# A change to a kernel

A Trainium2 kernel in raw Bass. Each change is traced through the code before it is run; then its result is given, and at the end why.

## The inputs

From the reference program:

~~~python
kernel_name = 'mk_decoder_preln_d1_seqx_r2_2d5325'
~~~

The reference program's inputs, by name, type and shape:

~~~text
x: float32 [4, 2048, 512]
ctx_1024: float32 [4, 128, 512]
mask_BxS2_bf1: bool [4, 128]
L0_attn_qkv_w: float32 [1536, 512]
L0_attn_qkv_b: float32 [1536]
L0_attn_out_w: float32 [512, 512]
L0_attn_out_b: float32 [512]
L0_xattn_Wq: float32 [512, 512]
L0_xattn_bq: float32 [512]
L0_xattn_Wk: float32 [512, 512]
L0_xattn_bk: float32 [512]
L0_xattn_Wv: float32 [512, 512]
L0_xattn_bv: float32 [512]
L0_xattn_Wo: float32 [512, 512]
L0_xattn_bo: float32 [512]
L0_ffn_Win: float32 [512, 64]
L0_ffn_bin_: float32 [64]
L0_ffn_W1: float32 [64, 16]
L0_ffn_b1: float32 [64, 16]
L0_ffn_W2: float32 [64, 16]
L0_ffn_b2: float32 [64]
L0_ffn_Wout: float32 [64, 512]
L0_ffn_bout: float32 [512]
~~~

## The kernel

This version passes the check below. Parts that the changes do not touch are left out, as marked.

~~~python
from contextlib import ExitStack
import numpy as np
import concourse.bass as bass
from concourse import mybir
F32 = mybir.dt.float32
F32R = mybir.dt.float32r
F16 = mybir.dt.float16
U8 = mybir.dt.uint8
ALU = mybir.AluOpType
ACT = mybir.ActivationFunctionType
AX = mybir.AxisListType
P = 128
D = 512
DK = D // P
R = 4
S = 2048
H = 16
DH = D // H
C = 128
TILES = S // P
SCALE = DH ** -0.5
EPS = 1e-5
CAUSAL_FILL = -10000.0
MASK_FILL = -100000000.0
MASK_FILL_HI = -99975168.0
MASK_FILL_LO = MASK_FILL - MASK_FILL_HI
M = 64
# ... lines 28 to 33 stand in the diff
    eng.wait_ge(sem, count)
def wait_each(eng, *pairs):
    pairs = [(sem, count if isinstance(count, int) else eng.snap(count)) for sem, count in pairs]
    for sem, count in pairs:
        wait(eng, sem, count)
def bcast(ap, n):
    return ap.rearrange("p (a b) -> p a b", b=1).to_broadcast([ap.shape[0], ap.shape[1], n])
def run_steps(eng, step, last=TILES - 1):
    for j in range(last + 1):
        step(j, j % 2)
def run_self_steps(eng, step):
    for j in (-1, 0, 1, 2):
        step(j, j % 2)
    with eng.Fori(0, (TILES - 6) // 2) as i:
        step(2 * i + 3, 1)
        step(2 * i + 4, 0)
    for j in range(TILES - 3, TILES + 2):
        step(j, j % 2)
# ... lines 52 to 57 left out
TB_TURNS = [("x", 0), ("x", 1), ("x", 2), ("x", 3), ("a", 0), ("a", 1), ("a", 2), ("a", 3)]
def first_block(nc, x_in, ctx_in, mask_in, x1_dram, st_dram, w_in, b_in, scratch, keep):
    with ExitStack() as stack:
        def sb(name, shape, dt=F32):
            return stack.enter_context(nc.sbuf_tensor(name, shape, dt))
        def sem(name):
            return stack.enter_context(nc.semaphore(name))
        ident, wqkv = keep["ident"], keep["wqkv"]
        with ExitStack() as early:
            stage_w = [early.enter_context(nc.sbuf_tensor(f"stage_w{h}", [P, DK, D], F32)) for h in range(2)]
        with ExitStack() as early:
            q_first = [early.enter_context(nc.sbuf_tensor(f"q_first{h}", [P, DK, R * P], F32R)) for h in range(2)]
# ... lines 70 to 72 left out
        with ExitStack() as early:
            ahead = keep["ahead"] = {name: early.enter_context(nc.sbuf_tensor(name, shape, dt))
                                     for name, shape, dt in CROSS_SMALL}
        with ExitStack() as early:
            def sb0(name, shape, dt=F32):
                return early.enter_context(nc.sbuf_tensor(name, shape, dt))
            wk = [sb0(f"wk{h}", [P, DK, D], F32R) for h in range(2)]
            ctxT = [sb0(f"ctxT{h}", [P, DK, R * C], F32R) for h in range(2)]
            ctx = sb0("ctx", [P, R, D])
            vT = sb0("vT", [P, DK, R * C])
# ... lines 83 to 89 stand in the diff
            raw1 = sb0("raw1", [P, DK, D])
            shift = sb0("shift", [P, 3, D])
            mask8 = sb0("mask8", [P, R * C], U8)
        qk = sb("qk", [P, 2, R, D])
        xres = [sb(f"xres{p}", [P, R, D]) for p in range(2)]
        v = sb("v", [P, R, D])
        prod = sb("prod", [P, R, D])
        attn = sb("attn", [P, R, D])
        aT = [[sb(f"aT{b}_{h}", [P, DK, P], F32R) for h in range(2)] for b in range(2)]
        x = [keep["x_tile"], sb("x_tile1", [P, R, D])]
        prod_pool = sb("prod_pool", [P, 2, D])
        wout = [None, sb("wout1", [P, DK, D], F32R)]
        wout[0] = sb("wout0", [P, DK, D], F32R)
        xn = sb("xn", [P, R, D])
        xT.append([sb(f"xT1_{h}", [P, DK, R * P], F32R) for h in range(2)])
        with ExitStack() as early:
            raw = [early.enter_context(nc.sbuf_tensor("raw0", [P, DK, D], F32)), raw1, raw2]
# ... lines 107 to 110 left out
        rvs = sb("rvs", [P, DK])
        fill = sb("fill", [P, 1])
        w_first = sb("w_first", [P, 3, D])
        wv = xT[1]
        khi = ctxT[1]
        logit = sb("logit", [P, R, R, H])
        prob = sb("prob", [P, R, R, H])
        top = sb("top", [P, R, H])
        total = sb("total", [P, R, H])
        stats = sb("stats", [P, R, 6])
        mv = sb("mv", [P, R, 2])
        vare = sb("vare", [P, R])
        rstd = sb("rstd", [P, R])
        nmr = sb("nmr", [P, R])
        half = sb("half", [P, R])
        tb = [stack.enter_context(nc.psum_tensor(f"tb{i}", [P, 512], F32)) for i in range(2)]
        qb = [stack.enter_context(nc.psum_tensor(f"qb{i}", [P, 512], F32)) for i in range(4)]
        ob = [stack.enter_context(nc.psum_tensor(f"ob{i}", [P, 512], F32)) for i in range(2)]
# ... lines 129 to 142 left out
        out_psum, x1_done = sem("out_psum"), sem("x1_done")
        in_ctx, in_mask, in_bkv, in_bias = sem("in_ctx"), sem("in_mask"), sem("in_bkv"), sem("in_bias")
        in_raw = [sem(f"in_raw{i}") for i in range(STAGES)]
        zeroed, ident_ready, in_bout = sem("zeroed"), sem("ident_ready"), sem("in_bout")
        p_hi, p_lo = sem("w_hi"), sem("w_lo")
# ... lines 148 to 153 stand in the diff
        shift_ready, w_fixed, xn_raw = sem("shift_ready"), sem("w_fixed"), sem("xn_raw")
        vscale = keep["vscale"]
        k_dram, v_dram = scratch["k"], scratch["v"]
        def chunk(c):
            cols = slice(c * D, (c + 1) * D)
            return w_in["wqkv"][:, cols], wqkv[0][:, :, cols], wqkv[1][:, :, cols]
        first = [(w_in["wv"], wv[0][:, :, :], wv[1][:, :, :]), (w_in["wk"], wk[0][:, :, :], wk[1][:, :, :]),
# ... lines 161 to 168 left out
        x0m_done, x0n_done, x0_psum, x0_hi, x0_lo = (sem(f"x0_{n}") for n in ("m", "n", "psum", "hi", "lo"))
# ... lines 170 to 172 left out
        w_hi, w_lo = sem("cw_hi"), sem("cw_lo")
# ... lines 174 to 185 left out
        block = stack.enter_context(nc.Block())
        @block.sync
        def _(sp):
            def rows(j):
                return bass.ds(j * P, P) if isinstance(j, int) else bass.ds(sp.snap(j * P), P)
            def load_piece(n):
                wait(sp, p_lo, FREED[n])
                sp.dma_start(raw[SLOT[n]][:, :, :],
                             first[n][0].rearrange("(k p) n -> p k n", p=P)).then_inc(in_raw[SLOT[n]], 16)
            def store_ctx():
                sp.wait_ge(mask_rows, 1)
                sp.dma_start(scratch["mask"].rearrange("r p c -> p r c"),
                             maskfill[:, :].rearrange("p (r c) -> p r c", c=C).bitcast(F32)).then_inc(m_out, 16)
                sp.wait_ge(k_lo, DK)
                for r in range(R):
# ... lines 201 to 210 stand in the diff
            sp.dma_start(x[0][:, :, :], x_in[:, 0:P, :].rearrange("t p d -> p t d")).then_inc(x_in_sem[0], 16)
            sp.dma_start(shift[:, :, :].rearrange("p c n -> p (c n)"),
                         b_in["bqkv"].rearrange("(o n) -> o n", o=1).to_broadcast([P, 3 * D])).then_inc(in_bias, 16)
            sp.dma_start(w_first[:, :, :].rearrange("p c n -> p (c n)"),
                         w_in["wqkv"][0:1, :].to_broadcast([P, 3 * D])).then_inc(in_bias, 16)
# ... lines 216 to 218 left out
            sp.dma_start(bout[:, :], b_in["bout"].rearrange("(o n) -> o n", o=1).to_broadcast([P, D])
                         ).then_inc(in_bout, 16)
            def step(j, p):
# ... lines 222 to 226 left out
                if has(j, 2):
                    at = rows(j + 2)
                    wait_each(sp, (xn_done, R * (j + 1)), (res_done, j + 1))
                    sp.dma_start(x[p][:, :, :],
                                 x_in[:, at, :].rearrange("t p d -> p t d")).then_inc(x_in_sem[p], 16)
                if is_step(j, TILES - 1):
# ... lines 233 to 245 left out
                    for n in (2, 3):
                        for dst, part in pieces[n][0]:
                            sp.dma_start(dst, part).then_inc(in_w[n], 16)
                if is_step(j, TILES):
                    sp.wait_ge(qk_sum, R * TILES)
                    load_rows(sp, 0, scratch, ahead, keep["k_in"], keep["v_in"], 0)
                    for dst, part in small_loads(ahead, b_in):
                        sp.dma_start(dst, part).then_inc(keep["in_small"], 16)
                if has(j, -1):
                    at = rows(j - 1)
# ... lines 256 to 258 left out
                if has(j, -2):
                    at = rows(j - 2)
# ... lines 261 to 263 left out
                    sp.dma_start(st_dram[:, at, :].rearrange("t p c -> p t c"), st[p][:, :, :]).then_inc(st_out[p], 16)
            run_self_steps(sp, step)
        @block.gpsimd
        def _(pool):
            def weigh(a, t):
# ... lines 269 to 272 left out
                for s in (0, 2):
                    wait(pool, pool_step, base + s)
                    nc.gpsimd.tensor_tensor(
# ... lines 276 to 278 left out
                        ALU.mult).then_inc(pool_step, 1)
                    pool.wait_ge(pool_step, base + s + 1)
                    dst = attn[:, t, :] if s == 0 else prod_pool[:, 0, :]
# ... lines 282 to 287 left out
            def step(j, p):
# ... lines 289 to 318 left out
            def first_norm():
# ... lines 320 to 322 left out
                for i in range(R):
# ... lines 324 to 326 left out
                    nc.gpsimd.tensor_tensor(x[1][:, i, :], x[1][:, i, :], keep["st"][:, i, 1:2].to_broadcast([P, D]),
                                            ALU.mult).then_inc(x0n_done, 1)
# ... lines 329 to 344 left out
        def _(pe):
# ... lines 346 to 369 left out
            def step(j, p):
                def turn_free(n):
                    kind, t = TB_TURNS[n - 2] if n >= 2 else TB_TURNS[n + 6]
                    at = j if n >= 2 else j - 1
# ... lines 374 to 522 left out
        def _(act):
            def step(j, p):
# ... lines 525 to 532 left out
                def x_hi(t):
# ... lines 534 to 539 left out
                    bank = tb[TB_TURNS.index(("x", t)) % 2][:, :]
                    nc.scalar.activation(xT[1 - p][0][:, :, tok], bank, ACT.Copy).then_inc(xt_hi, 1)
                def take(g):
# ... lines 543 to 551 left out
                    dst = v[:, t, :] if c == 2 else qk[:, c, t, :]
# ... lines 553 to 559 left out
                def split_hi(n, k=None):
# ... lines 561 to 566 left out
                    else:
                        nc.scalar.activation(whi, staging[:, :, :], ACT.Copy).then_inc(w_hi, 1)
                if is_step(j, -1):
                    for k in range(DK):
                        act.wait_ge(trans, k + 1)
                        nc.scalar.activation(ctxT[0][:, k, :], qb[k][:, :], ACT.Copy).then_inc(t_hi, 1)
                    first_hi(0)
                    first_hi(1)
                def first_norm_hi(i):
                    act.wait_ge(x0_psum, i + 1)
                    nc.scalar.activation(xT[1][0][:, :, i * P:(i + 1) * P], qb[i][:, :], ACT.Copy).then_inc(x0_hi, 1)
                def first_queries_hi(m):
# ... lines 579 to 582 left out
                    nc.scalar.activation(q_first[0][:, m, :], qb[m][:, :], ACT.Identity,
                                         bias=keep["bq"][:, m:m + 1]).then_inc(q0_hi, 1)
                def x1_sum(t):
# ... lines 586 to 590 left out
                    nc.scalar.activation(unused[:, t, :], xres[p][:, t, :], ACT.Copy,
                                         accum_out=sum1[:, t:t + 1]).then_inc(sum1_done, 1)
                def x1_mean():
# ... lines 594 to 601 left out
                    nc.scalar.activation(st[p][:, :, 0], sum1[:, :], ACT.Copy, scale=-1.0 / D).then_inc(mean1_done, 1)
                def x1_square(t):
# ... lines 604 to 607 left out
                    nc.scalar.activation(unused[:, t, :], xres[p][:, t, :], ACT.Square, bias=st[p][:, t, 0:1],
                                         accum_out=ssq[:, t:t + 1]).then_inc(ssq_done, 1)
                def x1_variance():
# ... lines 611 to 615 left out
                    nc.scalar.activation(vare1[:, :], ssq[:, :], ACT.Copy, scale=1.0 / D, bias=EPS).then_inc(var1_done, 1)
# ... lines 617 to 651 left out
                if has(j, 1):
# ... lines 653 to 661 left out
                    nc.scalar.activation(xn[:, :, 0], xn[:, :, 0], ACT.Copy, bias=1.0).then_inc(xn_done, R)
# ... lines 663 to 671 left out
                if is_step(j, 0):
                    for m in range(DK):
                        act.wait_ge(k_masked, m + 1)
                        nc.scalar.activation(khi[:, m, :], kT[:, m, :], ACT.Copy).then_inc(k_hi, 1)
# ... lines 676 to 680 left out
                    if t < 2:
                        x1_square(t + 2)
                x1_variance()
                if is_step(j, -1):
# ... lines 685 to 691 stand in the diff
                if is_step(j, 1):
                    act.wait_ge(v_out, 16 * 2 * R)
                for t in range(R):
                    a_hi(t)
# ... lines 696 to 698 left out
                if has(j):
                    wait(act, sub_done, j + 1)
                    nc.scalar.activation(prob[:, :, :, :], prob[:, :, :, :], ACT.Exp).then_inc(exp_done, 1)
            act.dma_start(mask8[:, :], mask_in.rearrange("b c -> (b c)").rearrange("(o n) -> o n", o=1).to_broadcast([P, R * C])
                          ).then_inc(in_mask, 16)
            for i, name in enumerate(("bk", "bv")):
                act.dma_start(bkv[:, i, :], b_in[name]).then_inc(in_bkv, 16)
            act.dma_start(keep["bq"][:, :], b_in["bq"]).then_inc(in_bq, 16)
            run_self_steps(act, step)
        @block.vector
        def _(dve):
            def step(j, p):
                a = j - 1
                def score_mul(t):
# ... lines 713 to 718 left out
                    nc.vector.tensor_tensor(prod[:, 0:n, :], qk[:, 1, 0:n, :],
                                            qk[:, 0, t:t + 1, :].to_broadcast([P, n, D]), ALU.mult).then_inc(qk_mul, 1)
# ... lines 721 to 728 left out
                def stats_of(n, ahead):
                    wait_x(dve, j, p, ahead)
# ... lines 731 to 741 left out
                def shift_mean():
# ... lines 743 to 746 left out
                    nc.vector.scalar_tensor_tensor(out=nmr[:, :], in0=mv[:, :, 0], scalar=-1.0, in1=rstd[:, :],
                                                   op0=ALU.mult, op1=ALU.mult).then_inc(nmr_done, 1)
                def softmax_top():
# ... lines 750 to 756 left out
                    nc.vector.tensor_tensor(prob[:, :, :, :], logit[:, :, :, :],
                                            top[:, :, :].rearrange("p t (o h) -> p t o h", o=1)
                                            .to_broadcast([P, R, R, H]), ALU.subtract).then_inc(sub_done, 1)
                def softmax_norm():
# ... lines 761 to 766 left out
                    nc.vector.reciprocal(total[:, :, :], total[:, :, :]).then_inc(rcp_done, 1)
                    wait(dve, rcp_done, a + 1)
                    nc.vector.tensor_tensor(prob[:, :, :, :], prob[:, :, :, :],
                                            total[:, :, :].rearrange("p t (o h) -> p t o h", o=1)
                                            .to_broadcast([P, R, R, H]), ALU.mult).then_inc(prob_done, 1)
                def weigh_mul(t):
# ... lines 773 to 777 left out
                    nc.vector.tensor_tensor(prod[:, :, :].rearrange("p s (h d) -> p (s h) d", d=DH),
                                            v[:, :, :].rearrange("p s (h d) -> p (s h) d", d=DH),
                                            bcast(prob[:, t, :, :].rearrange("p s h -> p (s h)"), DH),
                                            ALU.mult).then_inc(pv_mul, 1)
# ... lines 782 to 791 left out
                def a_lo(t):
# ... lines 793 to 795 left out
                    nc.vector.tensor_tensor(aT[t % 2][1][:, :, :].rearrange("p k n -> p (k n)"),
                                            tb[TB_TURNS.index(("a", t)) % 2][:, :],
                                            aT[t % 2][0][:, :, :].rearrange("p k n -> p (k n)").bitcast(F32),
                                            ALU.subtract).then_inc(at_lo, 1)
                def x_lo(t):
# ... lines 801 to 804 left out
                    nc.vector.tensor_tensor(xT[1 - p][1][:, :, tok],
                                            tb[TB_TURNS.index(("x", t)) % 2][:, :].rearrange("p (k n) -> p k n", n=P),
                                            xT[1 - p][0][:, :, tok].bitcast(F32),
                                            ALU.subtract).then_inc(xt_lo, 1)
# ... lines 809 to 859 left out
                if is_step(j, -1):
                    for k in range(DK):
                        dve.wait_ge(t_hi, k + 1)
                        nc.vector.tensor_tensor(ctxT[1][:, k, :], qb[k][:, :], ctxT[0][:, k, :].bitcast(F32),
                                                ALU.subtract).then_inc(t_lo, 1)
                    first_lo(0)
                    dve.wait_ge(in_bias, 32)
                    nc.vector.tensor_tensor(shift[:, :, :], shift[:, :, :], w_first[:, :, :], ALU.subtract).then_inc(shift_ready, 1)
# ... lines 868 to 956 left out
            def mask_tiles():
                dve.wait_ge(in_mask, 16)
                nc.vector.tensor_scalar(mask[:, :], mask8[:, :], -1.0, 1.0, ALU.mult, ALU.add).then_inc(mask_inv, 1)
                dve.wait_ge(mask_inv, 1)
                nc.vector.tensor_scalar(maskfill[:, :], mask[:, :], fill[:, 0:1], None, ALU.mult).then_inc(mask_rows, 1)
                dve.wait_ge(mask_rows, 1)
                nc.vector.tensor_scalar(mask[:, :], mask8[:, :], SCALE, None, ALU.mult).then_inc(mask_f, 1)
                dve.wait_ge(mask_f, 1)
            def value_scale(m):
# ... lines 966 to 971 left out
                nc.vector.reciprocal(rvs[:, m:m + 1], vscale[:, m:m + 1]).then_inc(v_rcp, 1)
                dve.wait_ge(v_rcp, m + 1)
                nc.vector.tensor_scalar(vT[:, m, :], vT[:, m, :], rvs[:, m:m + 1], None, ALU.mult).then_inc(v_unit, 1)
            def keys():
                dve.wait_ge(in_bkv, 32)
                for m in range(DK):
                    dve.wait_ge(k_prod, m + 1)
                    nc.vector.scalar_tensor_tensor(out=kT[:, m, :], in0=qb[m][:, :], scalar=bkv[:, 0, m:m + 1], in1=mask[:, :],
                                                   op0=ALU.add, op1=ALU.mult).then_inc(k_masked, 1)
            def keys_lo():
                for m in range(DK):
                    dve.wait_ge(k_hi, m + 1)
                    nc.vector.tensor_tensor(klo[:, m, :], kT[:, m, :], khi[:, m, :].bitcast(F32),
                                            ALU.subtract).then_inc(k_lo, 1)
# ... lines 986 to 992 stand in the diff
                last = nc.vector.memset(fill[DH * i:DH * i + 2, :], MASK_FILL_LO)
            last.then_inc(fill_ready, 1)
            dve.wait_ge(fill_ready, 2)
            for i in range(4):
                last = nc.vector.memset(fill[DH * i:DH * i + 1, :], MASK_FILL_HI)
# ... lines 998 to 1001 left out
            run_self_steps(dve, step)
def slot_turns(t):
    if t == 0:
        return [("out", 0), ("aT", 0), ("pv", 0), ("wo", 0), ("x2T", 0), ("pT", 0), ("pT", 1)]
    late = [("pT", 4 * t - 2), ("pT", 4 * t - 1)]
    if t < 3:
        return [("aT", t)] + late + [("out", t), ("wo", t), ("pv", t), ("x2T", t), ("pT", 4 * t), ("pT", 4 * t + 1)]
    return ([("aT", 3), ("xT", 0)] + late + [("wo", 3), ("xT", 1), ("out", 3), ("pv", 3), ("xT", 2), ("xT", 3),
            ("pT", 12), ("pT", 13), ("x2T", 3)] + [("q", m) for m in range(DK)] + [("pT", 14), ("pT", 15)])
TURNS = [turn for t in range(R) for turn in slot_turns(t)]
TURNS_OVER = {
    "pv": lambda j, i: 4 * j + i,
# ... lines 1014 to 1016 left out
    "pT": lambda j, i: 16 * j + i + 1,
# ... lines 1018 to 1025 left out
def active(j, kind, i):
    shift = {"pv": -(i == 0), "aT": -(i < 2), "wo": -(i < 2), "x2T": -(i < 3), "pT": 0,
             "xT": 1, "q": 1, "s": -1, "out": -2}[kind]
    return has(j, shift)
def tile_at(t, lag, parity):
    return (parity, t - lag) if t >= lag else (1 - parity, t - lag + 4)
END = TILES - 1
ENDING = [(END, "pT", 14), (END, "pT", 15), (TILES, "aT", 0), (END, "x2T", 3), (TILES, "pv", 0), (TILES, "wo", 0),
# ... lines 1034 to 1052 stand in the diff
    sp.dma_start(ahead["kt"][:, :, :, :].bitcast(F32),
# ... lines 1054 to 1061 stand in the diff
             (ahead["bin"][0:M, :], b_in["bin"]), (ahead["bin"][M:2 * M, :], b_in["bin"]),
             (ahead["b2"][0:M, :], b_in["b2"])]
    pairs += [(ahead["hinge"][M * z:M * z + M, n, :], b_in[name][z]) for n, name in enumerate(("w1", "b1", "w2"))
              for z in range(2)]
    return pairs
def cross_block(nc, x1_dram, st_dram, scratch, w_in, b_in, out, keep):
    with ExitStack() as stack:
        def sb(name, shape, dt=F32):
            return stack.enter_context(nc.sbuf_tensor(name, shape, dt))
        def sem(name):
            return stack.enter_context(nc.semaphore(name))
# ... lines 1073 to 1077 left out
        ahead = keep["ahead"]
        sb("bout_place", [P, D])
        for name, shape, dt in CROSS_SMALL:
            sb(f"{name}_place", shape, dt)
        kt, fill, v, bo, bf, hinge, bin_, b2 = (ahead[name] for name, _, _ in CROSS_SMALL)
# ... lines 1083 to 1089 left out
        prob = sb("prob_c", [P, H, C])
        pT = [sb(f"pT{h}", [C, H, P], F16) for h in range(2)]
        attn = sb("attn_c", [P, D])
        aT = [sb(f"aT_c{h}", [P, DK, P], F32R) for h in range(2)]
        xn2 = sb("xn2", [P, 2, D])
        x2T = [sb(f"x2T{h}", [P, DK, 4 * P], F32R) for h in range(2)]
        relu = sb("relu", [P, 4, 4 * P])
# ... lines 1097 to 1109 stand in the diff
        in_small = keep["in_small"]
        consts, k_zero = sem("c_consts"), sem("k_zero")
        x1_in = keep["x1_in"]
        k_in, v_in = keep["k_in"], keep["v_in"]
        xm_done, xn_done, res_done = (sem(f"c_{n}") for n in ("xm", "xn", "res"))
        bn2_done, mv2_done, var2_done, rstd2_done, x2m_done, xn2_done, bf_added = (
            sem(f"c_{n}") for n in ("bn2", "mv2", "var2", "rstd2", "x2m", "xn2", "bf_added"))
        scored, topped, exped, summed = sem("scored"), sem("topped"), sem("exped"), sem("summed")
# ... lines 1118 to 1120 left out
        small = small_loads(ahead, b_in)
        block = stack.enter_context(nc.Block())
        @block.sync
        def _(sp):
            def load_ctx(j, p):
                wait(sp, scored, 16 * j)
                wait(sp, psum["pv"], 4 * (j - 1))
                load_rows(sp, j // 4, scratch, ahead, k_in, v_in, p)
# ... lines 1129 to 1131 left out
            def tokens(first, count):
                first = first if isinstance(first, int) else sp.snap(first)
                return bass.ds(first, count)
            def store(j, p, t):
                at = tokens((j - 2) * (R * P) + t * P, P)
                wait(sp, taken["out"], TURNS_OVER["out"](j, t))
                sp.dma_start(out_flat[at, :], x2[p][:, t, :]).then_inc(stored[p][t], 16)
            def step(j, p):
                if has(j, 1):
                    at = tokens((j + 1) * (R * P), R * P)
                    wait(sp, xn_done, R * j)
                    wait(sp, res_done, R * (j + 1))
                    sp.dma_start(x1[:, :, :], x1_flat[at, :].rearrange("(t p) d -> p t d", p=P)).then_inc(x1_in, 16)
                    sp.dma_start(st[:, :, :], st_flat[at, :].rearrange("(t p) c -> p t c", p=P)).then_inc(x1_in, 16)
# ... lines 1146 to 1161 left out
        def _(pool):
            def step(j, p):
                def norm(i):
                    over = 4 * j + i + 1
                    wait(pool, psum["xT"], over - 4)
                    nc.gpsimd.tensor_tensor(xn[:, i, :], x1[:, i, :], st[:, i, 0:1].to_broadcast([P, D]),
                                            ALU.add).then_inc(xm_done, 1)
                    wait(pool, xm_done, over)
                    nc.gpsimd.tensor_tensor(xn[:, i, :], xn[:, i, :], st[:, i, 1:2].to_broadcast([P, D]),
                                            ALU.mult).then_inc(xn_done, 1)
                def residual(i, j=j):
                    wait(pool, taken["wo"], 4 * (j - 1) + i + 1)
                    nc.gpsimd.tensor_tensor(xr[(j + 1) % 2][:, i, :], x1[:, i, :], bo[:, :], ALU.add).then_inc(res_done, 1)
                def norm2(j, t):
                    if not active(j, "x2T", t):
                        return
                    over = TURNS_OVER["x2T"](j, t)
                    pp, tt = tile_at(t, 3, j % 2)
                    at = xn2[:, over % 2, :]
                    wait(pool, var2_done, over)
                    nc.gpsimd.tensor_tensor(rstd2[:, :], vare2[:, :], half[:, 0:1], ALU.pow).then_inc(rstd2_done, 1)
                    if j == TILES and t > 0:
                        wait(pool, xn2_done, over)
                    else:
                        wait(pool, psum["x2T"], over - 2)
                        nc.gpsimd.tensor_tensor(at, x2[pp][:, tt, :], mv2[:, 0:1].to_broadcast([P, D]),
                                                ALU.subtract).then_inc(x2m_done, 1)
                        wait(pool, x2m_done, over)
                        wait(pool, rstd2_done, over)
                        nc.gpsimd.tensor_tensor(at, at, rstd2[:, 0:1].to_broadcast([P, D]), ALU.mult).then_inc(xn2_done, 1)
                    nc.gpsimd.tensor_tensor(x2[pp][:, tt, :], x2[pp][:, tt, :], bf[:, :], ALU.add).then_inc(bf_added, 1)
# ... lines 1193 to 1215 left out
            nc.gpsimd.memset(half[:, :], -0.5)
            nc.gpsimd.memset(ones[:, :].bitcast(F32), 1.0).then_inc(k_zero, 1)
            pool.wait_ge(k_zero, 1)
            run_steps(pool, step, TILES + 1)
# ... lines 1220 to 1228 stand in the diff
                for n, (s, m) in enumerate(terms):
                    last = nc.tensor.matmul(dst, s, m, start=(n == 0), stop=(n == len(terms) - 1))
                return last
            def transpose_tile(dst, src):
                for k in range(DK):
                    last = nc.tensor.transpose(dst[:, k * P:(k + 1) * P], src[:, k * P:(k + 1) * P], ident[:, :])
                return last
            def step(j, p):
                def scores(t):
                    if not has(j):
                        return
                    cols = slice(t * P, (t + 1) * P)
                    if t == 0:
                        wait(pe, taken["q"], 4 * j)
                        wait(pe, k_in, 32 * (j + 1))
                        wait(pe, relu_done, PAIRS * (j - 1))
                    wait(pe, exped, 16 * j + 4 * t)
                    for i in range(4):
                        part = slice(DH * i, DH * (i + 1))
                        nc.tensor.matmul(sc[i][:, :], ones[part, :],
                                         fill[part, :].rearrange("p (o c) -> p o c", o=1).to_broadcast([DH, 4, C]),
# ... lines 1250 to 1259 left out
                def prob_T(i):
# ... lines 1261 to 1263 left out
                    wait(pe, exped, 16 * j + i + 1)
                    dst = bank(j, ("pT", i))
                    for h in range(4):
                        last = nc.tensor.transpose(dst[:, h * P:(h + 1) * P], prob[:, 4 * g + h, :], ident[:, :])
                    last.then_inc(psum["pT"], 1)
                def attn_T(t, j=j):
                    if not active(j, "aT", t):
                        return
                    wait(pe, taken["pv"], TURNS_OVER["aT"](j, t))
                    transpose_tile(bank(j, ("aT", t)), attn).then_inc(psum["aT"], 1)
                def ffn_out(t, j=j):
# ... lines 1275 to 1279 left out
                    dst = bank(j, ("out", t))
                    product(dst[:, :], [([gT[0][:, cols], gT[1][:, cols]],
                                         [wf[0][:, :, :], wf[1][:, :, :]])]).then_inc(psum["out"], 1)
                def out_proj(t, j=j):
                    if not active(j, "wo", t):
                        return
                    wait(pe, taken["aT"], TURNS_OVER["wo"](j, t))
                    dst = bank(j, ("wo", t))
                    product(dst[:, :], [([aT[0][:, k, :], aT[1][:, k, :]], [wo[0][:, k, :], wo[1][:, k, :]])
                                        for k in range(DK)]).then_inc(psum["wo"], 1)
                def norm_T(i):
# ... lines 1291 to 1293 left out
                    transpose_tile(bank(j, ("xT", i)), xn[:, i, :]).then_inc(psum["xT"], 1)
                def values(t, j=j):
                    if not active(j, "pv", t):
                        return
                    over = TURNS_OVER["pv"](j, t)
                    pp = (j - (t == 0)) % 2
# ... lines 1300 to 1310 stand in the diff
                    if not active(j, "x2T", t):
                        return
                    wait(pe, xn2_done, TURNS_OVER["x2T"](j, t))
                    transpose_tile(bank(j, ("x2T", t)), xn2[:, TURNS_OVER["x2T"](j, t) % 2, :]).then_inc(psum["x2T"], 1)
                def ffn_in(n):
# ... lines 1316 to 1318 left out
                    wait(pe, taken["x2T"], 4 * (n + 1))
                    if number == 0:
                        wait(pe, relu_done, PAIRS * n)
                    wait(pe, exped, 16 * j + 13 + number)
                    product(sc[number][:, :], [([win[0][:, k, :], win[1][:, k, :]], [x2T[0][:, k, :], x2T[1][:, k, :]])
                                               for k in range(DK)]).then_inc(psum["s"], 1)
                def queries(m):
                    if not has(j, 1):
                        return
                    if m == 0:
                        wait(pe, taken["xT"], 4 * (j + 1))
                    dst = bank(j, ("q", m))
                    ms = slice(m * P, (m + 1) * P)
                    product(dst[:, :], [([wq[0][:, k, ms], wq[1][:, k, ms]], [xT[0][:, k, :], xT[1][:, k, :]])
                                        for k in range(DK)]).then_inc(psum["q"], 1)
# ... lines 1334 to 1395 left out
        def _(act):
            def take_hi(j, kind, i, dst, func=ACT.Copy, **kw):
                wait(act, psum[kind], TURNS_OVER[kind](j, i))
                nc.scalar.activation(dst, ring[bank_of(j, (kind, i))][:, :], func, **kw).then_inc(hi[kind], 1)
            def step(j, p):
                def hinges(first, count, n=j - 1):
# ... lines 1402 to 1404 left out
                    wait(act, psum["s"], n + 1)
                    act.wait_ge(hinge_ready, 1)
                    for i in range(first, first + count):
                        wait(act, hinged, PAIRS * n + i - 3)
                        nc.scalar.activation(relu[:, i % 4, :], sc[number][:, :], ACT.Relu, bias=hinge[:, 1, i:i + 1],
                                             scale=hinge[:, 0, i:i + 1]).then_inc(relu_done, 1)
                def gate_hi(n=j - 1):
# ... lines 1412 to 1414 left out
                    wait(act, psum["out"], 4 * n)
                    nc.scalar.activation(gT[0][:, :], g_sb[:, :], ACT.Copy).then_inc(g_hi, 1)
                def exps(t, g):
                    if not has(j):
# ... lines 1419 to 1430 stand in the diff
                        return
                    g = i % 4
                    if g == 0:
                        wait(act, psum["pv"], 4 * j + i // 4)
                    take_hi(j, "pT", i, pT[0][:, 4 * g:4 * g + 4, :])
                def attn_hi(t, j=j):
                    if not active(j, "aT", t):
                        return
                    wait(act, psum["wo"], TURNS_OVER["wo"](j, t) - 1)
                    take_hi(j, "aT", t, aT[0][:, :, :])
                def norm_hi(i):
                    if not has(j, 1):
                        return
                    if i == 0:
                        wait(act, psum["q"], 4 * j)
                    take_hi(j, "xT", i, xT[0][:, :, i * P:(i + 1) * P])
                def norm2_hi(t, j=j):
                    if not active(j, "x2T", t):
                        return
                    if t == 3:
                        wait(act, psum["s"], j)
# ... lines 1452 to 1510 left out
        def _(dve):
            def take_lo(j, kind, i, dst, hi_part):
                wait(dve, hi[kind], TURNS_OVER[kind](j, i))
                src = ring[bank_of(j, (kind, i))][:, :]
                nc.vector.tensor_tensor(dst, src, hi_part, ALU.subtract).then_inc(taken[kind], 1)
            def step(j, p):
                def hinges(first, count, n=j - 1):
# ... lines 1518 to 1520 left out
                    for i in range(first, first + count):
                        wait(dve, relu_done, base + i + 1)
                        wait(dve, hinged, base + i)
                        if i == 0:
                            wait(dve, g_lo, n)
                            nc.vector.tensor_scalar(g_sb[:, :], relu[:, 0, :], hinge[:, 2, 0:1], b2[:, 0:1],
                                                    ALU.mult, ALU.add).then_inc(hinged, 1)
                        else:
                            nc.vector.scalar_tensor_tensor(out=g_sb[:, :], in0=relu[:, i % 4, :],
                                                           scalar=hinge[:, 2, i:i + 1], in1=g_sb[:, :],
                                                           op0=ALU.mult, op1=ALU.add).then_inc(hinged, 1)
                def gate_lo(n=j - 1):
# ... lines 1533 to 1535 left out
                    nc.vector.tensor_tensor(gT[1][:, :], g_sb[:, :], gT[0][:, :].bitcast(F32),
                                            ALU.subtract).then_inc(g_lo, 1)
                def norm2_last(t):
                    over = TURNS_OVER["x2T"](TILES, t)
                    pp, tt = tile_at(t, 3, TILES % 2)
                    wait(dve, rstd2_done, over)
                    wait(dve, psum["x2T"], over - 2)
                    nc.vector.tensor_scalar(xn2[:, over % 2, :], x2[pp][:, tt, :], mv2[:, 0:1], rstd2[:, 0:1],
                                            ALU.subtract, ALU.mult).then_inc(xn2_done, 1)
                def tops(t, g):
# ... lines 1546 to 1548 left out
                    if g == 0:
                        wait(dve, exped, 16 * j + 4 * t)
# ... lines 1551 to 1568 left out
                def add_out(t, j=j):
                    if not active(j, "out", t):
                        return
                    wait(dve, psum["out"], TURNS_OVER["out"](j, t))
                    if t == 0:
                        wait(dve, bf_added, 4 * (j - 1))
                    nc.vector.tensor_tensor(x2[j % 2][:, t, :], ring[bank_of(j, ("out", t))][:, :], x2[j % 2][:, t, :],
                                            ALU.add).then_inc(taken["out"], 1)
                def add_attn(t, j=j):
                    if not active(j, "wo", t):
                        return
                    over = TURNS_OVER["wo"](j, t)
                    pw, tw = tile_at(t, 2, j % 2)
                    wait(dve, psum["wo"], over)
                    wait(dve, res_done, over)
                    wait(dve, stored[pw][tw], 16 * ((j - (t < 2)) // 2))
                    nc.vector.tensor_tensor(x2[pw][:, tw, :], ring[bank_of(j, ("wo", t))][:, :], xr[pw][:, tw, :],
                                            ALU.add).then_inc(taken["wo"], 1)
                def statistics(t, j=j):
                    if not active(j, "wo", t):
                        return
                    over = TURNS_OVER["wo"](j, t)
                    pw, tw = tile_at(t, 2, j % 2)
                    wait(dve, taken["wo"], over)
                    nc.vector.bn_stats(stats2[:, :], x2[pw][:, tw, :]).then_inc(bn2_done, 1)
                    wait(dve, bn2_done, over)
                    wait(dve, xn2_done, over - 1)
                    nc.vector.bn_aggr(mv2[:, :], stats2[:, :]).then_inc(mv2_done, 1)
                    wait(dve, mv2_done, over)
                    nc.vector.tensor_scalar(vare2[:, :], mv2[:, 1:2], EPS, None, ALU.add).then_inc(var2_done, 1)
                def normalise(t, j=j):
# ... lines 1600 to 1614 stand in the diff
                    prob_lo(j, 15)
                    hinges(0, 2)
                    normalise(0, TILES)
                    norm2_lo(3)
# ... lines 1619 to 1681 left out
                if is_step(j, 0):
                    dve.wait_ge(in_small, 16 * len(small))
                    dve.wait_ge(consts, 1)
                    nc.vector.scalar_tensor_tensor(out=hinge[:, 1, :], in0=hinge[:, 0, :], scalar=bin_[:, 0:1],
                                                   in1=hinge[:, 1, :], op0=ALU.mult, op1=ALU.add).then_inc(hinge_ready, 1)
                for m in range(DK):
# ... lines 1688 to 1692 left out
                    if has(j, 1):
                        wait(dve, hi["q"], TURNS_OVER["q"](j, m))
                        nc.vector.scalar_tensor_tensor(out=q[1][:, m, :], in0=ring[bank_of(j, ("q", m))][:, :],
                                                       scalar=bq[:, m:m + 1], in1=q[0][:, m, :].bitcast(F32),
                                                       op0=ALU.add, op1=ALU.subtract).then_inc(taken["q"], 1)
            nc.vector.memset(b2[M:2 * M, :], 0.0).then_inc(consts, 1)
            run_steps(dve, step)
def build_program(nc, x, ctx, mask, w, b, out, debug_x1=None):
# ... lines 1701 to 1707 stand in the diff
            return stack.enter_context(nc.sbuf_tensor(name, shape, dt))
        keep = {"ident": sb("ident", [P, P]), "vscale": sb("vscale", [P, DK])}
        keep["x_tile"] = sb("x_tile0", [P, R, D])
        keep["st"] = sb("st_c", [P, R, 2])
        keep["st_self"] = [sb(f"st{p}", [P, R, 2]) for p in range(2)]
        keep["bq"] = sb("bq", [P, DK])
        for name in ("in_small", "k_in"):
            keep[name] = stack.enter_context(nc.semaphore(name))
        for name in ("x1_out", "st_out", "v_in"):
            keep[name] = [stack.enter_context(nc.semaphore(f"{name}{p}")) for p in range(2)]
        keep["x_in"] = stack.enter_context(nc.semaphore("x_in0"))
        keep["x1_in"] = stack.enter_context(nc.semaphore("x1_in"))
        keep["wqkv"] = [sb(f"wqkv{h}", [P, DK, 3 * D], F32R) for h in range(2)]
        for name, first, width in (("wq", 0, D), ("wo", D, D), ("win", 2 * D, 2 * M), ("wf", 2 * D + 2 * M, P)):
            keep[name] = [part[:, :, first:first + width] for part in keep["wqkv"]]
        first_block(nc, x, ctx, mask, x1_dram, st_dram, w, b, scratch, keep)
        if debug_x1 is None:
            cross_block(nc, x1_dram, st_dram, scratch, w, b, out, keep)
def kernel(**inputs):
# ... lines 1727 to 1730 left out
    def dram(name, array):
        arrays[name] = np.ascontiguousarray(array)
        return nc.dram_tensor(name, arrays[name].shape, mybir.dt.from_np(arrays[name].dtype),
                              kind="ExternalInput").ap()
# ... lines 1735 to 1754 left out
~~~

## The check

Each version is built for the chip and then run in the instruction-level simulator with its race detector on. The run must end, and the outputs must be finite and agree with the reference within bounds. A version can fail by a data race, a semaphore race, a deadlock, NaN or inf, wrong values, a read of memory that it has not written, or a refusal by the build. The simulator fills memory that was never written with NaN and refuses most reads of bytes that still belong to an earlier tile. The race detector takes semaphore waits and drains, with what follows from them, as order. Queue order serves between TensorE's matmuls and transposes, except in the row-tile case below; on another engine it does not order a compute instruction's write after an earlier compute instruction's read, whatever the distance. It also counts as data races, when nothing orders them, two engines on one PSUM bank and 32-partition quadrant, reads included; two matmuls from different row tiles of one tiling mode into one bank and quadrant; and two Pool instructions in which different Q7 cores both read or both write the same 16 partitions, the cores being counted from each operand's start partition. A wait on an engine's compute instruction covers its earlier compute instructions. Most reads of SBUF or PSUM bytes last written under another tensor's name are refused, padding included.

## Change 1, to the kernel above

~~~diff
--- before.py
+++ after.py
@@ -28,6 +28,7 @@
 INNER = 16
 PAIRS = INNER // 2
 PASSES = ((0, 0), (0, 1), (1, 0))
+VW = DH + 2
 def wait(eng, sem, count):
     if isinstance(count, int) and count <= 0:
         return
@@ -83,7 +84,7 @@
             with ExitStack() as later:
                 klo = later.enter_context(nc.sbuf_tensor("klo", [P, DK, R * C], F32R))
             kT = sb0("kT", [P, DK, R * C])
-            vparts = sb0("vparts", [P, R, 2, D], F16)
+            vparts = sb0("vparts", [P, R, 2, H, VW], F16)
             raw2 = sb0("raw2", [P, DK, D])
             mask = sb0("mask", [P, R * C])
             maskfill = sb0("maskfill", [P, R * C], F32R)
@@ -148,6 +149,7 @@
         trans, t_hi, t_lo = sem("trans"), sem("t_hi"), sem("t_lo")
         v_prod, v_sb, v_max, v_rcp, v_unit = sem("v_prod"), sem("v_sb"), sem("v_max"), sem("v_rcp"), sem("v_unit")
         v_trans, v_h, v_l = sem("v_trans"), sem("v_h"), sem("v_l")
+        v_ones = sem("v_ones")
         k_prod, k_masked, k_hi, k_lo = sem("k_prod"), sem("k_masked"), sem("k_hi"), sem("k_lo")
         mask_f, mask_inv, fill_ready, mask_rows = sem("mask_f"), sem("mask_inv"), sem("fill_ready"), sem("mask_rows")
         k_out, v_out, m_out = sem("k_out"), sem("v_out"), sem("m_out")
@@ -201,10 +203,11 @@
                     cols = slice(r * C, (r + 1) * C)
                     sp.dma_start(k_dram[r, :, 0, :, :], khi[:, :, cols].bitcast(F32)).then_inc(k_out, 16)
                     sp.dma_start(k_dram[r, :, 1, :, :], klo[:, :, cols].bitcast(F32)).then_inc(k_out, 16)
+                sp.wait_ge(v_ones, 2)
                 sp.wait_ge(v_l, R)
                 for r in range(R):
                     for a in range(2):
-                        sp.dma_start(v_dram[r, :, a, :], vparts[:, r, a, :]).then_inc(v_out, 16)
+                        sp.dma_start(v_dram[r, :, a, :, :], vparts[:, r, a, :, :]).then_inc(v_out, 16)
             sp.dma_start(ctx[:, :, :], ctx_in.rearrange("b c d -> c b d")).then_inc(in_ctx, 16)
             load_piece(0)
             load_piece(1)
@@ -685,7 +688,8 @@
                     first_hi(3)
                     for r in range(R):
                         act.wait_ge(v_trans, r + 1)
-                        nc.scalar.activation(vparts[:, r, 0, :], (tb + ob)[r][:, :], ACT.Copy).then_inc(v_h, 1)
+                        nc.scalar.activation(vparts[:, r, 0, :, 0:DH], (tb + ob)[r][:, :].rearrange("p (h d) -> p h d", d=DH),
+                                             ACT.Copy).then_inc(v_h, 1)
                 if is_step(j, 0):
                     first_hi(4)
                     first_hi(5)
@@ -986,7 +990,12 @@
             def values():
                 for r in range(R):
                     dve.wait_ge(v_h, r + 1)
-                    nc.vector.tensor_tensor(vparts[:, r, 1, :], (tb + ob)[r][:, :], vparts[:, r, 0, :], ALU.subtract).then_inc(v_l, 1)
+                    nc.vector.tensor_tensor(vparts[:, r, 1, :, 0:DH],
+                                            (tb + ob)[r][:, :].rearrange("p (h d) -> p h d", d=DH),
+                                            vparts[:, r, 0, :, 0:DH], ALU.subtract).then_inc(v_l, 1)
+            nc.vector.memset(vparts[:, :, :, :, DH:VW].rearrange("p r a h e -> p (r a h) e"), 0.0).then_inc(v_ones, 1)
+            dve.wait_ge(v_ones, 1)
+            nc.vector.memset(vparts[:, :, 0, :, DH:DH + 1], 1.0).then_inc(v_ones, 1)
             nc.vector.memset(fill[:, :], 0.0).then_inc(fill_ready, 1)
             dve.wait_ge(fill_ready, 1)
             for i in range(4):
@@ -1034,19 +1043,34 @@
           (TILES, "aT", 1), (TILES, "x2T", 0), (TILES, "wo", 1), (TILES, "x2T", 1), (TILES, "x2T", 2)]
 ENDING += [(j, "out", i) for j in (TILES, TILES + 1) for i in range(R)]
 RING = [(j, kind, i) for j in range(TILES) for kind, i in TURNS
-        if active(j, kind, i) and (j, kind, i) not in ENDING] + ENDING
-PLACE = {turn: n for n, turn in enumerate(RING)}
+        if (j, kind, i) not in ENDING] + ENDING
+def ring_places():
+    place, user, n = {}, {}, 0
+    for turn in RING:
+        width = 2 if turn[1] == "pv" else 1
+        if n % 4 + width > 4:
+            n += 1
+        place[turn] = n
+        for at in range(n, n + width):
+            user[at] = turn
+        n += width
+    return place, user
+PLACE, USER = ring_places()
 def bank_of(j, turn):
     return PLACE[(j, *turn)] % 4
 def head_of(slot):
     return 4 * (slot % 4) + slot // 4
-def bank_before(j, turn):
-    at = PLACE[(j, *turn)] - 4
-    if at < 0:
-        return None
-    step, kind, i = RING[at]
-    return kind, TURNS_OVER[kind](step, i)
-CROSS_SMALL = [("kt", [P, 2, DK, C], F32R), ("fillrows", [P, C], F32R), ("v_c", [C, 2, 2, D], F16),
+def banks_before(j, turn):
+    first = PLACE[(j, *turn)]
+    found = []
+    for at in range(first, first + (2 if turn[0] == "pv" else 1)):
+        at -= 4
+        while at >= 0 and (at not in USER or not active(*USER[at])):
+            at -= 4
+        if at >= 0 and USER[at] not in found:
+            found.append(USER[at])
+    return [(kind, TURNS_OVER[kind](step, i)) for step, kind, i in found]
+CROSS_SMALL = [("kt", [P, 2, DK, C], F32R), ("fillrows", [P, C], F32R), ("v_c", [C, 2, 2, H, VW], F16),
                ("bo", [P, D], F32), ("bf", [P, D], F32), ("hinge", [P, 3, PAIRS], F32), ("bin", [P, 1], F32),
                ("b2", [P, 1], F32)]
 def load_rows(sp, row, scratch, ahead, k_in, v_in, p):
@@ -1054,8 +1078,8 @@
                  scratch["k"].rearrange("r p a m c -> (r p) a m c")[row * P:(row + 1) * P, :, :, :]).then_inc(k_in, 16)
     sp.dma_start(ahead["fillrows"][:, :].bitcast(F32),
                  scratch["mask"].rearrange("r p c -> (r p) c")[row * P:(row + 1) * P, :]).then_inc(k_in, 16)
-    sp.dma_start(ahead["v_c"][:, p, :, :],
-                 scratch["v"].rearrange("r c a n -> (r c) a n")[row * P:(row + 1) * P, :, :]).then_inc(v_in[p], 16)
+    sp.dma_start(ahead["v_c"][:, p, :, :, :],
+                 scratch["v"].rearrange("r c a h n -> (r c) a h n")[row * P:(row + 1) * P, :, :, :]).then_inc(v_in[p], 16)
 def small_loads(ahead, b_in):
     pairs = [(ahead["bo"][:, :], b_in["bo"].rearrange("(o n) -> o n", o=1).to_broadcast([P, D])),
              (ahead["bf"][:, :], b_in["bf"].rearrange("(o n) -> o n", o=1).to_broadcast([P, D])),
@@ -1097,13 +1121,16 @@
         g_sb = sb("g_sb", [P, 4 * P])
         gT = [sb(f"gT{h}", [P, 4 * P], F32R) for h in range(2)]
         ntop = sb("ntop", [P, H])
-        total = sb("total_c", [P, 2, H])
-        rtotal = sb("rtotal", [P, H])
+        rtotal = sb("rtotal", [P, 2, H // 2])
         half = sb("half_c", [P, R])
         stats2, mv2, vare2, rstd2 = (sb(f"{n}_2", sh) for n, sh in
                                      (("stats", [P, 6]), ("mv", [P, 2]), ("vare", [P, 1]), ("rstd", [P, 1])))
         sc = [stack.enter_context(nc.psum_tensor(f"sc{m}", [P, 512], F32)) for m in range(4)]
-        ring = [stack.enter_context(nc.psum_tensor(f"ring{i}", [P, 512], F32)) for i in range(4)]
+        ring_all = stack.enter_context(nc.psum_tensor("ring", [P, 4, 512], F32))
+        ring = [ring_all[:, i, :] for i in range(4)]
+        def value_sums(j, t):
+            first = bank_of(j, ("pv", t))
+            return ring_all[:, first:first + 2, 0:8 * (DH + 1)].rearrange("p b (h e) -> p b h e", e=DH + 1)
         psum = {k: sem(f"psum_{k}") for k in TURNS_OVER}
         taken = {k: sem(f"taken_{k}") for k in TURNS_OVER}
         hi = {k: sem(f"hi_{k}") for k in ("xT", "x2T", "aT", "pT", "q")}
@@ -1220,9 +1247,8 @@
         @block.tensor
         def _(pe):
             def bank(j, turn):
-                before = bank_before(j, turn)
-                if before:
-                    wait(pe, taken[before[0]], before[1])
+                for kind, over in banks_before(j, turn):
+                    wait(pe, taken[kind], over)
                 return ring[bank_of(j, turn)]
             def product(dst, terms):
                 terms = [(s[a], m[b]) for s, m in terms for a, b in PASSES]
@@ -1300,11 +1326,13 @@
                     wait(pe, taken["pT"], 4 * over)
                     if t == 1:
                         pe.wait_ge(v_in[pp], 16 * (j // 2 + 1))
-                    dst = bank(j, ("pv", t))
+                    bank(j, ("pv", t))
+                    dst = value_sums(j, t)
                     for h in range(H):
-                        head = slice(head_of(h) * DH, (head_of(h) + 1) * DH)
+                        head = head_of(h)
                         for n, (a, b) in enumerate(PASSES):
-                            last = nc.tensor.matmul(dst[:, head], pT[a][:, h, :], v[:, pp, b, head],
+                            last = nc.tensor.matmul(dst[:, head // 8, head % 8, :], pT[a][:, h, :],
+                                                    v[:, pp, b, head, 0:DH + 1],
                                                     start=(n == 0), stop=(n == 2))
                     last.then_inc(psum["pv"], 1)
                 def norm2_T(t, j=j):
@@ -1419,12 +1447,9 @@
                         return
                     wait(act, topped, 16 * j + 4 * t + g + 1)
                     wait(act, psum["pT"], 16 * j + 4 * t - 3 + g)
-                    if g == 0:
-                        wait(act, taken["pv"], 4 * j + t - 1)
                     for h in range(4 * g, 4 * g + 4):
                         last = nc.scalar.activation(prob[:, h, :], sc[g][:, (h % 4) * C:(h % 4 + 1) * C],
-                                                    ACT.Exp, bias=ntop[:, h:h + 1],
-                                                    accum_out=total[:, t % 2, head_of(h):head_of(h) + 1])
+                                                    ACT.Exp, bias=ntop[:, h:h + 1])
                     last.then_inc(exped, 1)
                 def prob_hi(j, i):
                     if not has(j):
@@ -1600,15 +1625,15 @@
                     if not active(j, "pv", t):
                         return
                     over = TURNS_OVER["pv"](j, t)
-                    wait(dve, exped, 4 * over)
+                    sums = value_sums(j, t)
                     wait(dve, taken["pv"], over - 1)
-                    nc.vector.reciprocal(rtotal[:, :], total[:, (t - 1) % 2, :]).then_inc(summed, 1)
+                    wait(dve, psum["pv"], over)
+                    nc.vector.reciprocal(rtotal[:, :, :], sums[:, :, :, DH]).then_inc(summed, 1)
                     wait(dve, summed, over)
-                    wait(dve, psum["pv"], over)
                     wait(dve, psum["aT"], over - 1)
-                    nc.vector.tensor_tensor(attn[:, :].rearrange("p (h d) -> p h d", d=DH),
-                                            ring[bank_of(j, ("pv", t))][:, :].rearrange("p (h d) -> p h d", d=DH),
-                                            bcast(rtotal[:, :], DH), ALU.mult).then_inc(taken["pv"], 1)
+                    nc.vector.tensor_tensor(attn[:, :].rearrange("p (b h d) -> p b h d", b=2, d=DH), sums[:, :, :, 0:DH],
+                                            rtotal[:, :, :].rearrange("p b (h o) -> p b h o", o=1).to_broadcast([P, 2, H // 2, DH]),
+                                            ALU.mult).then_inc(taken["pv"], 1)
                 def ending():
                     attn_lo(0, TILES)
                     prob_lo(j, 14)
@@ -1701,7 +1726,7 @@
     x1_dram = debug_x1 if debug_x1 is not None else nc.dram_tensor("x1_scratch", [R, S, D], F32).ap()
     st_dram = nc.dram_tensor("st_scratch", [R, S, 2], F32).ap()
     scratch = {"k": nc.dram_tensor("k_scratch", [R, P, 2, DK, C], F32).ap(),
-               "v": nc.dram_tensor("v_scratch", [R, C, 2, D], F16).ap(),
+               "v": nc.dram_tensor("v_scratch", [R, C, 2, H, VW], F16).ap(),
                "mask": nc.dram_tensor("mask_scratch", [R, P, C], F32).ap()}
     with ExitStack() as stack:
         def sb(name, shape, dt=F32):
~~~

### Trace

1. Hunks in order.
- `VW = DH + 2` = 34.
- `vparts` becomes [P, R, 2, H, VW] F16.
- New semaphore `v_ones`.
- `store_ctx` waits `v_ones` 2 and stores 5-D rows.
- ACT writes `vparts[..., 0, :, 0:DH]`.
- DVE writes the low half likewise; two new memsets fill columns 32 and 33.
- `RING`, `ring_places`, `USER`, `banks_before`: a "pv" turn takes two adjacent banks.
- `v_c` is [C, 2, 2, H, VW]; `load_rows` follows.
- `total` goes, `rtotal` is [P, 2, 8]; the ring is one PSUM tensor; `value_sums` is added.
- `bank` waits on several earlier users.
- `values` writes 33 columns per head.
- `exps` drops `accum_out` and one wait.
- `normalise` takes its sums from PSUM.
- `v_scratch` is reshaped.

2. Ones column. The high part gets 1.0 in column 32, the low part 0. With `PASSES` (0,0),(0,1),(1,0) column 32 sums p_hi·1 + p_hi·0 + p_lo·1, which is the sum of the probabilities. The memset of 1.0 waits for `v_ones` 1, and the store waits for 2. Columns 0:32 come from ACT and DVE. All 34 columns are written before the store. Values close.

3. Shapes. `head_of(h)` gives the true head, 0 to 15; head 9 goes to bank 1, slot 1, columns 33 to 65. Eight slots are 264 fp32, 1056 of 2048 bytes, so each matmul stays in one bank. Each head's three-pass group ends before the next head's `start` clears that bank's bits, so the bit clearing that the Trainium skill describes under PSUM loses nothing. `attn` as "(b h d)" has the same head order. Each DVE instruction has one PSUM tensor input, which is legal.

4. Ring, step 0: out0 0, aT0 1, pv0 2-3, wo0 4, x2T0 5, and so on; wo2 sits on bank 2, so pv2 skips bank 3 and takes 0-1. A step has 44 turns, 48 places and one skip here, so step 1 begins at 49: out0 49, aT0 50, pv0 52-53. Its predecessors are 48 (pT15) and 49 (out0). At step 1 out is inactive, so the walk goes on to 45. Should a later pv0 wait on out0 two turns back, would that form a cycle? That would depend on whether DVE runs `add_out(0)` before `normalise(0)`, in lines left out. In the ending, pv0's predecessors are pT14 and pT15, or pT15 and aT0 after a skip; DVE takes all three before `normalise(0, TILES)`. No cycle shows in print.

5. Removed waits. `taken["pv"]` in `exps` guarded only `total`, which is gone; `prob` still has its `psum["pT"]` wait. `exped` in `normalise` is implied by `psum["pv"]`, since PE transposed after it. `rtotal` keeps `taken["pv"]` over-1 before it is overwritten. Closed.

6. Placement in the cross block. `v_c` grows from 4096 to 4352 bytes in `ahead` and in `v_c_place` alike. The small set is 4096+512+4352+2048+2048+96+4+4 = 13160 bytes before padding. `ahead` starts where `qk` starts, as the scope of `ahead` and the one after it are freed before `qk`, and `qk` has 16384 bytes. The load waits for `qk_sum`. It still fits.

7. Placement in the first block. `vparts` lies in the freed `early` scope, so the tensors from `qk` on reuse its bytes. It grows from 8192 to 4·2·16·34·2 = 8704. Offsets from that base:
- early: `wk` 0-16384, `ctxT` to 32768, `ctx` to 40960, `vT` to 49152, `kT` to 57344 (`klo` shares its place), `vparts` 57344-66048, `raw2` 66048-74240, `mask` to 76288, `maskfill` to 78336, `raw1` to 86528, `shift` to 92672, `mask8` to 93184.
- later: `qk` to 16384, `xres` to 32768, `v` to 40960, `prod` to 49152, `attn` to 57344, four `aT` of 2048 to 65536, `x_tile1` 65536-73728, `prod_pool` to 77824, `wout1` to 86016, `wout0` to 94208.

Before the change `vparts` matched `aT` exactly, `raw2` matched `x_tile1`, `mask` plus `maskfill` matched `prod_pool`, and `raw1` matched `wout1`. Now every boundary from `vparts` on slips by 512 bytes.

8. Who guards the new overlap of `vparts` 65536-66048 with `x[1]`? Those bytes are the end of `vparts[:, 3, 1]`, whose block starts at 57344+7·1088 = 64960. They are written by `v_l` turn 4 (columns 0:32) and the memset of 0.0 (columns 32 and 33), and read by the last `v_dram` store. `x[1][:, 0, 0:128]` is first filled by SP at step -1, p = 1: `wait_each(sp, (xn_done, R * (j + 1)), (res_done, j + 1))` has both counts 0, so both return at once. Any guard that frees `raw2` for this load lies in lines 222 to 226, left out; it had no need to concern `vparts`.

9. The printed guard for `vparts` reuse is on ACT: `if is_step(j, 1): act.wait_ge(v_out, 16 * 2 * R)`, placed before `a_hi` writes `aT`. It comes two steps after the `x[1]` load and on another queue. If `store_ctx` is issued first on SP, its read of `vparts[:, 3, 1]` and the `x[1]` write are two DMAs in flight. The Trainium skill's DMA page says that neither the same queue nor the same engine orders two DMAs; only the completion semaphore does. If `store_ctx` comes later, the store reads bytes that `x[1]` overwrote. Only an unseen SP wait on `v_out` could close this.

10. The other slipped edges. `raw1`'s last 512 bytes now lie under `wout0`'s first 512, and `maskfill`'s last 512 under `wout1`. `wout0` formerly lay only over `shift` and `mask8`. A low-part read of `raw1` on DVE beside an ACT write of `wout0`, or the `m_out` store beside `wout1`, would be further unordered pairs; the piece order is in lines left out. `raw2`'s tail under `prod_pool` is used much later and is milder.

11. Weighing. Arithmetic, banks and the new semaphore hold in print. The 512-byte slip puts `vparts` under `x[1]`, whose first load has only zero-count printed waits, while the single printed `v_out` wait protects `aT`. The first fault expected is an unordered pair on SBUF, the `x[1]` DMA against the `v_dram` store. A stale-name read is the second possibility, a ring cycle a distant third. The forecast is a data race.

Verdict before the run: it fails with a data race (chance of passing: 20 in 100).

### Result

The version failed with a data race.

~~~text
RaceCondition: Single-core race (core 0)
WRITE(vparts) without proper synchronization with prior op WRITE(x_tile1) that updates x_in1 to 16, but this WRITE only waited on x_in1 >= 0. The prior op is SDMA packets on HWDGE queue of SP (qSPDynamicHW) engines 0,1,2,3,4,5,6,7,8,9,10,11,12,13,14,15 (#10 on engine 0).
Prior Instruction I-65 :  SP DMACopy wait:S[w_lo]>=3 out=[dt.float32@x_tile1_set:[[2048, 128], [512, 4], [1, 512]]] in=[dt.float32@in_x_set+65536:[[512, 128], [1048576, 4], [1, 512]]] queue=qSPDynamicHW mode=Copy oob_is_err=True cce_op=AluOpType.bypass single_packet=False ant_dge_precooked=True  update:S[x_in1]+=16
Current Instruction I-4155 : DVE TensorTensor wait:S[v_h]>=4 out=[dt.float16@vparts_set+3808:[[4352, 128], [34, 16], [1, 32]]] in=[dt.float32@ob1_set:[[512, 128], [1, 512]], dt.float16@vparts_set+3264:[[4352, 128], [34, 16], [1, 32]]] op=AluOpType.subtract  update:S[v_l]++1
~~~

## Trying a fix

Steps 7 and 8 found it: `vparts`, at 4352 elements per partition, reaches under `x_tile1`. I-65 is the `x[1]` load raising `x_in1` to 16; I-4155, waiting on `v_h` 4, is `values()` at `r` 3, low part, offset 3808. The old size restores every boundary.

~~~diff
--- before.py
+++ after.py
@@ -85,5 +85,5 @@
                 klo = later.enter_context(nc.sbuf_tensor("klo", [P, DK, R * C], F32R))
             kT = sb0("kT", [P, DK, R * C])
-            vparts = sb0("vparts", [P, R, 2, H, VW], F16)
+            vparts = sb0("vparts", [P, R, 2, D], F16)
             raw2 = sb0("raw2", [P, DK, D])
             mask = sb0("mask", [P, R * C])
@@ -92,4 +92,5 @@
             shift = sb0("shift", [P, 3, D])
             mask8 = sb0("mask8", [P, R * C], U8)
+            vtail = sb0("vtail", [P, 2 * H, VW - DH], F16)
         qk = sb("qk", [P, 2, R, D])
         xres = [sb(f"xres{p}", [P, R, D]) for p in range(2)]
@@ -150,5 +151,5 @@
         v_prod, v_sb, v_max, v_rcp, v_unit = sem("v_prod"), sem("v_sb"), sem("v_max"), sem("v_rcp"), sem("v_unit")
         v_trans, v_h, v_l = sem("v_trans"), sem("v_h"), sem("v_l")
-        v_ones = sem("v_ones")
+        v_ones, v_tail = sem("v_ones"), sem("v_tail")
         k_prod, k_masked, k_hi, k_lo = sem("k_prod"), sem("k_masked"), sem("k_hi"), sem("k_lo")
         mask_f, mask_inv, fill_ready, mask_rows = sem("mask_f"), sem("mask_inv"), sem("fill_ready"), sem("mask_rows")
@@ -204,9 +205,13 @@
                     sp.dma_start(k_dram[r, :, 0, :, :], khi[:, :, cols].bitcast(F32)).then_inc(k_out, 16)
                     sp.dma_start(k_dram[r, :, 1, :, :], klo[:, :, cols].bitcast(F32)).then_inc(k_out, 16)
-                sp.wait_ge(v_ones, 2)
                 sp.wait_ge(v_l, R)
                 for r in range(R):
                     for a in range(2):
-                        sp.dma_start(v_dram[r, :, a, :, :], vparts[:, r, a, :, :]).then_inc(v_out, 16)
+                        sp.dma_start(v_dram[r, :, a, :, 0:DH],
+                                     vparts[:, r, a, :].rearrange("p (h d) -> p h d", d=DH)).then_inc(v_out, 16)
+            sp.wait_ge(v_ones, 2)
+            for r in range(R):
+                sp.dma_start(v_dram[r, :, :, :, DH:VW].rearrange("c a h e -> c (a h) e"), vtail[:, :, :]).then_inc(v_tail, 16)
+            sp.wait_ge(v_tail, 16 * R)
             sp.dma_start(ctx[:, :, :], ctx_in.rearrange("b c d -> c b d")).then_inc(in_ctx, 16)
             load_piece(0)
@@ -689,6 +694,5 @@
                     for r in range(R):
                         act.wait_ge(v_trans, r + 1)
-                        nc.scalar.activation(vparts[:, r, 0, :, 0:DH], (tb + ob)[r][:, :].rearrange("p (h d) -> p h d", d=DH),
-                                             ACT.Copy).then_inc(v_h, 1)
+                        nc.scalar.activation(vparts[:, r, 0, :], (tb + ob)[r][:, :], ACT.Copy).then_inc(v_h, 1)
                 if is_step(j, 0):
                     first_hi(4)
@@ -991,10 +995,8 @@
                 for r in range(R):
                     dve.wait_ge(v_h, r + 1)
-                    nc.vector.tensor_tensor(vparts[:, r, 1, :, 0:DH],
-                                            (tb + ob)[r][:, :].rearrange("p (h d) -> p h d", d=DH),
-                                            vparts[:, r, 0, :, 0:DH], ALU.subtract).then_inc(v_l, 1)
-            nc.vector.memset(vparts[:, :, :, :, DH:VW].rearrange("p r a h e -> p (r a h) e"), 0.0).then_inc(v_ones, 1)
+                    nc.vector.tensor_tensor(vparts[:, r, 1, :], (tb + ob)[r][:, :], vparts[:, r, 0, :], ALU.subtract).then_inc(v_l, 1)
+            nc.vector.memset(vtail[:, :, :], 0.0).then_inc(v_ones, 1)
             dve.wait_ge(v_ones, 1)
-            nc.vector.memset(vparts[:, :, 0, :, DH:DH + 1], 1.0).then_inc(v_ones, 1)
+            nc.vector.memset(vtail[:, 0:H, 0:1], 1.0).then_inc(v_ones, 1)
             nc.vector.memset(fill[:, :], 0.0).then_inc(fill_ready, 1)
             dve.wait_ge(fill_ready, 1)
~~~

`vparts` is 8192 bytes again, so all later offsets return. `vtail` adds 128 bytes at 92672, inside `wout0`; SP waits `v_tail` 64 before loading anything, which likely orders all writers of `wout0`. The scratch rows keep 34 columns and `v_out` keeps its 128. Risks are one more semaphore, short DMA runs, and the untested ring: a hidden wait cycle or cross-block race could now show. Chance of passing: 66 in 100.

The patched version passed the check.

The run confirms that restoring the old size of `vparts` cures the fault and keeps the ones column; nothing ran on a chip. It does not prove the `v_tail` wait by itself. That the wait orders all writers of `wout0` is a guess at left-out lines. The patch gives up storing each 34-column row in one piece and the overlap of SP's first loads with the tail stores. The `v_tail` wait could likely stand later.

## Why change 1 failed

The rule comes from the check and the message: two writes of the same SBUF bytes, one by a DMA and one by DVE, need a semaphore wait between them. Before the change `vparts` lay exactly under `aT`, whose reuse is guarded by `act.wait_ge(v_out, 16 * 2 * R)`. A chip would likely be harmed (not run): with two live tensors on shared bytes, either the token tile or the value parts lose data.

The trace in hindsight. The trace's forecast was right. Steps 7 and 8 decided it, and their offsets recount correctly.

Step 11 is false in the pair, "the `x[1]` DMA against the `v_dram` store": the message pairs that load with the DVE write of `vparts`.

Step 9 is false in "Only an unseen SP wait on `v_out` could close this". The load ran before the `v_l` write that `store_ctx` waits for, so `store_ctx` stands behind the load on SP, and a wait on `v_out` before the load would hang. The restored layout closes it with no wait between the two. The branch "the store reads bytes that `x[1]` overwrote" skips the DVE write, which the message places after the load.

Steps 4, 8, 9 and 10 rested partly on left-out lines; the load's unseen guard proved to be `w_lo` >= 3, the semaphore that the code holds in `p_lo`. The other slipped edges in step 10 are gone in the patched version, whose pass also settles the ring doubt for the simulator.

To carry over. When a tensor in a freed allocation scope changes size, add up both the early and the later layout in bytes, and check that each wait guarding reuse still covers every early tensor under the reused bytes.
